# A change to a kernel

A Trainium2 kernel in raw Bass. Each change is traced through the code before it is run; then its result is given, and at the end why.

## The inputs

From the reference program:

~~~python
kernel_name = 'mk_flamingo_gated_d2_seqx_r4_b286a4'
~~~

The reference program's inputs, by name, type and shape:

~~~text
x: float32 [4, 1024, 256]
ctx_1024: float32 [4, 77, 256]
mask_BxS_ff1: float32 [4, 1024]
mask_BxS2_ik0: int32 [4, 77]
g_xattn: float32 [2]
g_ffn: float32 [2]
L0_xattn_Ws: float32 [256, 256]
L0_xattn_W: float32 [256, 256]
L0_xattn_w: float32 [256, 1]
L0_xattn_b: float32 [1, 256]
L0_xattn_Wcw: float32 [1, 256]
L0_xattn_bcw: float32 [1]
L0_xattn_Wcb: float32 [1, 256]
L0_xattn_bcb: float32 [1]
L0_ffn_W: float32 [256, 256]
L0_ffn_b: float32 [256]
L0_ffn_lora_down: float32 [4, 100]
L0_ffn_lora_up: float32 [50, 4]
L0_ffn_down_aux: float32 [100, 256]
L0_ffn_up_aux: float32 [256, 50]
L1_xattn_Wq: float32 [256, 256]
L1_xattn_bq: float32 [256]
L1_xattn_Wk: float32 [256, 256]
L1_xattn_bk: float32 [256]
L1_xattn_Wv: float32 [256, 256]
L1_xattn_bv: float32 [256]
L1_xattn_Wo: float32 [256, 256]
L1_xattn_bo: float32 [256]
L1_ffn_router_w: float32 [16, 256]
L1_ffn_bias: float32 [16]
L1_ffn_gate_w: float32 [16, 256, 256]
L1_ffn_up_w: float32 [16, 256, 256]
L1_ffn_down_w: float32 [16, 256, 256]
L1_ffn_sh_gate_w: float32 [256, 512]
L1_ffn_sh_up_w: float32 [256, 512]
L1_ffn_sh_down_w: float32 [512, 256]
~~~

## The kernel

This version passes the check below. Parts that the changes do not touch are left out, as marked.

~~~python
from contextlib import ExitStack
import numpy as np
import concourse.bass as bass
from concourse import mybir
F32 = mybir.dt.float32
F16 = mybir.dt.float16
I32 = mybir.dt.int32
ALU = mybir.AluOpType
ACT = mybir.ActivationFunctionType
AX = mybir.AxisListType.X
P = 128
D = 256
KC = D // P
B, S, TXT = 4, 1024, 77
TOK = 512
NT = TOK // P
STEPS = B * S // TOK
# ... lines 18 to 20 left out
PAIRS = HC * TXT
# ... lines 22 to 24 left out
GRP = -(-TXT // 4)
# ... lines 26 to 28 left out
NEG = -1e30
SCALE = 2.5
EPS = 1e-5
# ... lines 32 to 44 stand in the diff
        self.const, self.r, self.half = const, r, const % HALVES
    def at(self, per, k):
        return self.const * per + k if self.r is None else self.r * (2 * per) + (self.const * per + k)
    def batch_at(self, per, k):
        return self.batch() * per + k if self.r is None else self.r * per + (self.const // 2 * per + k)
    def batch(self):
        return self.const // 2 if self.r is None else self.r + self.const // 2
    def index(self):
        return self.const if self.r is None else self.r * 2 + self.const
class Chain:
    def __init__(self, eng, sem):
        self.eng, self.sem, self.n, self.per, self.at = eng, sem, 0, None, None
    def begin(self, at):
        self.at, self.n = at, 0
    def end(self):
        assert self.per in (None, self.n)
        self.per = self.n
    def link(self, ins):
        ins.then_inc(self.sem, 1)
        self.n += 1
        self.eng.wait_ge(self.sem, self.at(self.per or 0, self.n))
def build(nc, a, out):
    ctx = ExitStack()
    with ctx:
        ctx.enter_context(nc.allow_non_contiguous_dma(reason="small vectors and matrices, once"))
        def sb(name, shape, dt=F32):
            return ctx.enter_context(nc.sbuf_tensor(name, shape, dt))
        def sem(name):
            return ctx.enter_context(nc.semaphore(name))
# ... lines 74 to 76 left out
        down = sb("down", [P, 3, 2, KC, D], F16)
        W0h, W0l, W1h, W1l, Wqh, Wql, Wkh, Wkl, Wvh, Wvl, Woh, Wol = (
            sb(n, [P, KC, D], F16) for n in ("W0h", "W0l", "W1h", "W1l", "Wqh", "Wql",
                                             "Wkh", "Wkl", "Wvh", "Wvl", "Woh", "Wol"))
# ... lines 81 to 86 left out
        text_bias = sb("text_bias", [P, KC, B * TXT])
        scan_norm = sb("scan_norm", [P, 2, 2, NT])
        text_now = sb("text_now", [P, KC, TXT])
# ... lines 90 to 93 left out
        ctxT_hi, ctxT_lo = sb("ctxT_hi", [P, KC, B * TXT], F16), sb("ctxT_lo", [P, KC, B * TXT], F16)
        gains = sb("gains", [P, 4])
        bcol = sb("bcol", [P, KC])
# ... lines 97 to 106 left out
        xT_hi, xT_lo = sb("xT_hi", [P, KC, TOK], F16), sb("xT_lo", [P, KC, TOK], F16)
        eT_hi, eT_lo = sb("eT_hi", [P, 2, KC, TOK], F16), sb("eT_lo", [P, 2, KC, TOK], F16)
# ... lines 109 to 113 left out
        qT_hi, qT_lo = sb("qT_hi", [P, KC, TOK], F16), sb("qT_lo", [P, KC, TOK], F16)
# ... lines 115 to 121 left out
        hid_hi, hid_lo = sb("hid_hi", [P, 4, TOK], F16), sb("hid_lo", [P, 4, TOK], F16)
# ... lines 123 to 128 left out
        ctxT = work[:, 0:KC * B * TXT].rearrange("p (k t) -> p k t", k=KC)
# ... lines 130 to 149 left out
        rank_a = work[:, 0:512].bitcast(F16).rearrange("p (t e f) -> p t e f", t=NT, e=E)
        rank_b = work[:, 1024:1536].bitcast(F16).rearrange("p (t e f) -> p t e f", t=NT, e=E)
        rs = work[:, 2048:2048 + 11 * NT * E].rearrange("p (r t e) -> p r t e", r=11, t=NT)
# ... lines 153 to 160 stand in the diff
        psU = ctx.enter_context(nc.psum_tensor("psU", [P, 2, 512], F32))
        psY = ctx.enter_context(nc.psum_tensor("psY", [P, 2, D], F32))
        RHO = 2
        consts = sem("consts")
        x_loaded = sem("x_loaded")
        xscan_loaded = sem("xscan_loaded")
        stored = [sem("stored0"), sem("stored1")]
# ... lines 168 to 174 stand in the diff
            sem(n) for n in ("setup_pe", "setup_dve", "setup_act", "setup_chain", "pool_chain"))
        ctx8_ready, kv_ps, kv_hi, kv_lo, kv_chain = (
            sem(n) for n in ("ctx8_ready", "kv_ps", "kv_hi", "kv_lo", "kv_chain"))
        xn_scan, xT_scan, hi_scan, lo_scan = (sem(n) for n in ("xn_scan", "xT_scan", "hi_scan", "lo_scan"))
        feat_ready = sem("feat_ready")
# ... lines 180 to 185 left out
        h_ready = sem("h_ready")
        rho_part = sem("rho_part")
        rhoT_ready, rho_ps = sem("rhoT_ready"), sem("rho_ps")
        sm_sub, sm_exp = sem("sm_sub"), sem("sm_exp")
# ... lines 190 to 198 left out
        logit_ps, score_ready = sem("logit_ps"), sem("score_ready")
# ... lines 200 to 209 left out
        def expert(e, what):
            if e < E:
                return w256(a[f"L1_ffn_{what}_w"][e])
            s = e - E
            if what == "down":
# ... lines 215 to 231 stand in the diff
            if e >= 0:
                return ex, e
            return (Step(ex.const - 1, ex.r), e + EX) if ex.const else None
# ... lines 235 to 241 left out
        def kv_stage(i, sc, st):
            if st is None:
                return (sc, i - KV0) if sc and sc.const == 0 else (None, 0)
            return (st, i - KV) if st.half == 0 and st.const else (None, 0)
# ... lines 246 to 254 left out
        def _(sp):
            def load_x(st):
                if st.const:
                    sp.wait_ge(xn_ready, st.at(3, -2))
                sp.dma_start(xin[:, :, :], xv[st.index()]).then_inc(x_loaded, 16)
            def load_scan(st):
                if st.const:
                    sp.wait_ge(xn_scan, st.at(1, 0))
                sp.dma_start(xscan[:, :, :], xv[st.index()]).then_inc(xscan_loaded, 16)
            load_scan(Step(0))
            sp.dma_start(ctx_rows[0:TXT], a["ctx_1024"].rearrange("b t d -> t b d")).then_inc(text_loaded, 16)
            sp.dma_start(Ws, w256(a["L0_xattn_Ws"])).then_inc(text_loaded, 16)
            sp.dma_start(wcol[:, :], a["L0_xattn_w"].rearrange("(k p) o -> p (k o)", p=P)).then_inc(text_loaded, 16)
            sp.dma_start(bcol[:, :], a["L0_xattn_b"].rearrange("o (k p) -> p (k o)", p=P)).then_inc(text_loaded, 16)
            smalls = ["L0_xattn_W", "L0_ffn_W", "L1_xattn_Wk", "L1_xattn_Wv", "L1_xattn_Wq", "L1_xattn_Wo"]
            for n, name in enumerate(smalls):
                dst = small_stage[n].rearrange("p (k d) -> p k d", k=KC)
                sp.dma_start(dst, w256(a[name])).then_inc(small_loaded[n], 16)
            for n, name in enumerate(("Wcw", "Wcb")):
                sp.dma_start(wc_cols[:, n, :], a[f"L0_xattn_{name}"].rearrange("o (k p) -> p (o k)", p=P)).then_inc(wc_loaded, 16)
            for n, name in enumerate(("bcw", "bcb")):
                sp.dma_start(bc_row[:, n:n + 1], a[f"L0_xattn_{name}"].partition_broadcast(P)).then_inc(wc_loaded, 16)
            sp.dma_start(mask_int, a["mask_BxS2_ik0"].partition_broadcast(P)).then_inc(wc_loaded, 16)
            sp.dma_start(up_rows, a["L0_ffn_up_aux"].rearrange("(c p) u -> p c u", p=P)).then_inc(lora_loaded, 16)
            sp.dma_start(lora_dT[0:100], a["L0_ffn_lora_down"].rearrange("r d -> d r")).then_inc(lora_loaded, 16)
            sp.dma_start(lora_uT[0:4], a["L0_ffn_lora_up"].rearrange("u r -> r u")).then_inc(lora_loaded, 16)
            sp.dma_start(down_aux[0:100], a["L0_ffn_down_aux"]).then_inc(lora_loaded, 16)
            sp.dma_start(rw_rows[0:E], a["L1_ffn_router_w"].rearrange("e (k p) -> e k p", k=KC)).then_inc(lora_loaded, 16)
            for n, name in enumerate(("g_xattn", "g_ffn")):
                sp.dma_start(gains[:, 2 * n:2 * n + 2], a[name].partition_broadcast(P)).then_inc(rows_loaded, 16)
            for dst, name in ((bq, "L1_xattn_bq"), (bk, "L1_xattn_bk")):
                sp.dma_start(dst[:, :], a[name].rearrange("(k p) -> p k", p=P)).then_inc(rows_loaded, 16)
            for dst, name in ((b1_row, "L0_ffn_b"), (bo_row, "L1_xattn_bo"), (bv_row, "L1_xattn_bv"), (rbias, "L1_ffn_bias")):
# ... lines 288 to 318 stand in the diff
                    before = Step(ex.const - 1, ex.r)
                    sp.wait_ge(y_used, before.at(HID, HID))
# ... lines 321 to 336 stand in the diff
                sp.wait_ge(stored[h], 16 * B)
        @block.gpsimd
        def _(pool):
# ... lines 340 to 345 left out
            pool.wait_ge(text_loaded, 64)
            for k in range(KC):
                last = pool.tensor_tensor(wslide[:, k, 31:32], wslide[:, k, 31:32], wcol[:, k:k + 1], ALU.add)
            last.then_inc(consts, 1)
            cn.link(pool.memset(head_mask[:, :, :], 1.0))
            cn.link(pool.affine_select(out=head_mask[:, :, :], in_=head_mask[:, :, :], compare_op=ALU.is_ge, fill=0.0,
                                       base=0, pattern=[[-DH, HC], [0, TXT]], channel_multiplier=1))
            pool.affine_select(out=head_mask[:, :, :], in_=head_mask[:, :, :], compare_op=ALU.is_ge, fill=0.0,
                               base=DH - 1, pattern=[[DH, HC], [0, TXT]], channel_multiplier=-1).then_inc(consts, 1)
            cn.link(pool.memset(pair_mask[:, :, :, :], 1.0))
            cn.link(pool.affine_select(out=pair_mask[:, :, :, :], in_=pair_mask[:, :, :, :], compare_op=ALU.is_ge, fill=0.0,
                                       base=0, pattern=[[P, PCH], [-TXT, HC], [0, DH]], channel_multiplier=1))
            pool.affine_select(out=pair_mask[:, :, :, :], in_=pair_mask[:, :, :, :], compare_op=ALU.is_ge, fill=0.0,
                               base=TXT - 1, pattern=[[-P, PCH], [TXT, HC], [0, DH]], channel_multiplier=-1).then_inc(consts, 1)
            cn.link(pool.memset(head_sel[:, :, :, :], 0.0))
            pool.affine_select(out=head_sel[:, :, :, :], in_=head_sel[:, :, :, :], compare_op=ALU.not_equal, fill=1.0,
                               base=0, pattern=[[-HC, KC], [-1, HC], [0, TXT]], channel_multiplier=1).then_inc(consts, 1)
# ... lines 363 to 368 left out
            pool.memset(peakT[:, :], 0.0).then_inc(consts, 1)
            def slot(i, sc, st, ex):
# ... lines 371 to 377 stand in the diff
                if kst and 0 <= k0 < KVN:
                    for n in range(2 * k0, min(2 * (k0 + 1), 9)):
                        pool.wait_ge(kv_hi, kst.batch_at(9, n + 1))
                        lo, hi, src = kv_parts(n)
                        pool.tensor_tensor(lo, src, hi, ALU.subtract).then_inc(kv_lo, 1)
                if st is None:
                    return
                for m in range(2 * PCH):
                    if i == SCORE_SLOTS[m]:
# ... lines 387 to 393 stand in the diff
                for n, (lh, ll, rh, rl) in enumerate(terms):
                    pe.matmul(out_, lh, rh, start=n == 0, stop=False)
# ... lines 396 to 401 left out
            pe.wait_ge(text_loaded, 64)
            for b in range(B):
                for k in range(KC):
                    last = turn(psG[:, k, b * TXT:(b + 1) * TXT], ctx_rows[0:TXT, b, k * P:(k + 1) * P], TXT)
            last.then_inc(setup_pe, 1)
            pe.wait_ge(setup_dve, 1)
            for c in range(KC):
                for k in range(KC):
                    last = pe.matmul(psU[:, c, 0:B * TXT], Ws[:, k, c * P:(c + 1) * P], ctxT[:, k, :],
                                     start=k == 0, stop=k == KC - 1)
            last.then_inc(setup_pe, 1)
            def setup_rest():
                pe.wait_ge(wc_loaded, 80)
                for n in range(2):
                    for k in range(KC):
                        last = pe.matmul(psG[:, n, 0:B * TXT], wc_cols[:, n, k:k + 1].to_broadcast([P, P]), ctxT[:, k, :],
                                         start=k == 0, stop=k == KC - 1)
                last.then_inc(setup_pe, 1)
                pe.wait_ge(lora_loaded, 80)
                for c in range(2):
                    pe.transpose(psY[0:50, 0, c * P:(c + 1) * P], up_rows[:, c, :], ident[:, :])
                for k in range(KC):
                    turn(psY[:, 1, 128 + k * E:128 + (k + 1) * E], rw_rows[0:E, k, :], E)
                pe.matmul(psF[0:4, 2, 0:D], lora_dT[0:100, :], down_aux[0:100, :], start=True, stop=True).then_inc(setup_pe, 1)
                pe.wait_ge(setup_dve, 4)
                pe.matmul(psF[0:50, 2, 0:D], lora_uT[0:4, 0:50], lora1[0:4, :], start=True, stop=True).then_inc(setup_pe, 1)
                pe.wait_ge(setup_dve, 5)
                pe.wait_ge(small_loaded[1], 16)
                wnat = small_stage[1].rearrange("p (o d) -> p o d", o=2)
                for k in range(KC):
                    pe.matmul(psU[:, k, 0:D], lora2[0:50, k * P:(k + 1) * P], up_auxT[0:50, :], start=True, stop=False)
                    for o in range(2):
                        last = pe.matmul(psU[:, k, o * P:(o + 1) * P], wnat[:, o, k * P:(k + 1) * P], ident[:, :],
                                         start=False, stop=o == 1)
                last.then_inc(setup_pe, 1)
            def gate_up(ex, q):
# ... lines 438 to 440 left out
                if ex.const == 0 and f == 0:
                    pe.wait_ge(split_done, 3 * e + 2)
# ... lines 443 to 448 left out
            def down_half(ex, e, hf):
# ... lines 450 to 454 left out
                for t in (2 * hf, 2 * hf + 1):
                    last = product(psY[:, t % 2], [(hid_hi[:, (2 * e + f) % 4, t * P:(t + 1) * P],
                                                    hid_lo[:, (2 * e + f) % 4, t * P:(t + 1) * P],
                                                    down[:, e % 3, 0, f], down[:, e % 3, 1, f]) for f in range(2)])
# ... lines 459 to 464 left out
            def rho_set(st, g, c):
                js = range(min(4, TXT - 4 * g))
                pe.wait_ge(h_ready, st.at(2 * TXT, 8 * g + (c + 1) * len(js)))
                for j in js:
                    n = 8 * g + c * len(js) + j
# ... lines 470 to 482 stand in the diff
                    for c in range(KC):
# ... lines 484 to 489 stand in the diff
                            if st.const == 0:
                                pe.wait_ge(consts, 2)
                            else:
# ... lines 493 to 499 stand in the diff
                    due = halves_at(ex, i)
                    if due:
# ... lines 502 to 504 left out
                if sc:
                    scan(i, sc)
                kst, k0 = kv_stage(i, sc, st)
# ... lines 508 to 514 stand in the diff
                        if n >= 2:
                            pe.wait_ge(kv_hi, kst.batch_at(9, n - 1))
                        if n < 4:
# ... lines 518 to 526 left out
                                                                      Wvh[:, k, :], Wvl[:, k, :]) for k in range(KC)])
                        last.then_inc(kv_ps, 1)
                if st is None:
# ... lines 530 to 547 stand in the diff
                    pe.wait_ge(lo_ready, st.at(8, 2))
                    for t in range(NT):
                        last = product(psF[:, t // 2, t % 2 * D:t % 2 * D + D],
                                       [(xT_hi[:, k, t * P:(t + 1) * P], xT_lo[:, k, t * P:(t + 1) * P],
# ... lines 552 to 554 left out
                if i == LN3T:
                    pe.wait_ge(xn_ready, st.at(3, 2))
                    transpose_x(xT_ps)
                if i == QPROJ:
                    pe.wait_ge(lo_ready, st.at(8, 4))
                    for c in range(KC):
                        product(psF[:, c], [(Wqh[:, k, c * P:(c + 1) * P], Wql[:, k, c * P:(c + 1) * P],
                                             xT_hi[:, k], xT_lo[:, k]) for k in range(KC)]).then_inc(q_ps, 1)
# ... lines 563 to 613 left out
                if i == WO:
                    pe.wait_ge(lo_ready, st.at(8, 6))
                    for t in range(NT):
                        last = product(psF[:, t // 2, t % 2 * D:t % 2 * D + D],
                                       [(xT_hi[:, k, t * P:(t + 1) * P], xT_lo[:, k, t * P:(t + 1) * P],
# ... lines 619 to 621 left out
                if i == LN4T:
                    pe.wait_ge(xn_ready, st.at(3, 3))
                    transpose_x(xT_ps)
                if i == ROUTE:
                    pe.wait_ge(lo_ready, st.at(8, 8))
                    for t in range(NT):
                        last = product(psF[:, 0, t * E:(t + 1) * E],
# ... lines 629 to 635 stand in the diff
        def _(act):
            def high_half(dst, ready, per, n, st, done):
# ... lines 638 to 649 stand in the diff
                        js = range(min(4, TXT - 4 * g))
                        if s >= 2:
                            act.wait_ge(rho_part, st.at(SETS, s - 1))
                        for j in js:
                            n = 8 * g + c * len(js) + j
                            act.activation(tanh_tiles[:, n % HRING], feat[:, c], ACT.Tanh,
                                           bias=text_now[:, c, 4 * g + j:4 * g + j + 1]).then_inc(h_ready, 1)
            def slot(i, sc, st, ex):
                if sc:
                    scan(i, sc)
                if ex:
                    if i % 3 > 0:
                        q = 2 * (i // 3) + i % 3 - 1
                        act.wait_ge(g_done, ex.at(HID, q + 1))
                        if q >= 4 or ex.const:
# ... lines 665 to 667 left out
                        act.copy(hid_hi[:, q % 4], tile3[:, q % 3]).then_inc(ghi_done, 1)
                    if i % 3 < 2:
                        q = 2 * (i // 3) + i % 3
                        act.wait_ge(gu_ps, ex.at(HID, q + 1))
                        if q >= 3 or ex.const:
                            act.wait_ge(glo_done, ex.at(HID, q - 2))
# ... lines 674 to 681 stand in the diff
                    act.wait_ge(sm_sub, st.at(1, 1))
                    act.activation(sm[:, 2], sm[:, 1], ACT.Exp).then_inc(sm_exp, 1)
                if i == FILM:
# ... lines 685 to 688 left out
                if i == LN2T:
                    high_half(xT_hi, xT_ps, 8, 0, st, hi_ready)
                if i == LN3T:
                    high_half(xT_hi, xT_ps, 8, 1, st, hi_ready)
                if i == QPROJ:
                    for c in range(KC):
                        act.wait_ge(q32_ready, st.at(2, c + 1))
                        act.copy(qT_hi[:, c], xn_t[:, c]).then_inc(q_hi, 1)
# ... lines 697 to 706 left out
                if i == OT:
                    high_half(xT_hi, xT_ps, 8, 2, st, hi_ready)
                if i == LN4T:
                    if st.const >= 2:
                        act.wait_ge(gu_ps, st.at(HID, -HID))
                    high_half(eT_hi[:, st.half], xT_ps, 8, 3, st, hi_ready)
                if i == ROUTE:
# ... lines 714 to 720 stand in the diff
            su.begin(lambda per, k: k)
            fr = Chain(dve, front_chain)
            sn = Chain(dve, scan_chain)
            kv = Chain(dve, kv_chain)
            def split(ch, hi, lo, src):
                ch.link(dve.tensor_copy(hi, src))
                return dve.tensor_tensor(lo, src, hi, ALU.subtract)
# ... lines 728 to 743 stand in the diff
                    d = dst.rearrange("p (j i) -> p i j", j=4)
                    op(d[:, 0:whole, :], src[:, 0:4 * whole].rearrange("p (i j) -> p i j", j=4))
                    su.link(op(d[:, whole, 0:TXT - 4 * whole], src[:, 4 * whole:TXT]))
                dve.wait_ge(setup_pe, 3)
                dve.wait_ge(wc_loaded, 80)
                for b in range(B):
                    for n, dst in enumerate((coef_w, coef_b)):
                        by_slot(dst[:, b], psG[:, n, b * TXT:(b + 1) * TXT], lambda d, s: dve.tensor_copy(d, s))
                    by_slot(text_mask[:, b], mask_int[:, b],
                            lambda d, s: dve.tensor_scalar(d, s, 1.0, -NEG, ALU.subtract, ALU.mult))
                dve.wait_ge(setup_pe, 4)
                dve.tensor_copy(up_auxT[0:50, :], psY[0:50, 0, :])
                split(su, RWh[:, :, :], RWl[:, :, :], psY[:, 1, 128:128 + KC * E].rearrange("p (k e) -> p k e", k=KC))
                dve.tensor_copy(lora1[0:4, :], psF[0:4, 2, 0:D]).then_inc(setup_dve, 1)
                dve.wait_ge(setup_pe, 5)
                dve.tensor_copy(lora2[0:50, :], psF[0:50, 2, 0:D]).then_inc(setup_dve, 1)
                for n, (hi, lo) in ((2, (Wkh, Wkl)), (3, (Wvh, Wvl)), (4, (Wqh, Wql)), (5, (Woh, Wol))):
                    dve.wait_ge(small_loaded[n], 16)
                    split(su, hi[:, :, :], lo[:, :, :], small_stage[n].rearrange("p (k d) -> p k d", k=KC))
                dve.wait_ge(setup_pe, 6)
                split(su, W1h[:, :, :], W1l[:, :, :], psU[:, :, 0:D]).then_inc(setup_dve, 1)
                dve.wait_ge(setup_act, 1)
                dve.wait_ge(rows_loaded, 128)
                dve.tensor_scalar(b1_row[:, :], b1_row[:, :], gains[:, 2:3], None, ALU.mult)
                dve.tensor_scalar(bo_row[:, :], bo_row[:, :], gains[:, 1:2], None, ALU.mult)
                dve.tensor_scalar(bq[:, :], bq[:, :], float(DH) ** -0.5, None, ALU.mult)
                su.link(dve.memset(combine[:, :, :, E:EX], 0.5))
                su.link(dve.tensor_scalar(combine[:, :, :, E:EX], combine[:, :, :, E:EX], gains[:, 3:4], None, ALU.mult))
                dve.wait_ge(consts, 9)
            def split_expert(n):
                e, what = staged[n]
                dve.wait_ge(stage_loaded[n % 3], 16 * (n // 3 + 1))
                if what == "down":
                    if e >= 4:
                        dve.wait_ge(down_stored[e % 4], 32 * (e // 4))
                    hi, lo, src = hid_hi[:, e % 4], hid_lo[:, e % 4], stage[n % 3]
                else:
                    hi, lo = (gate_hi, gate_lo) if what == "gate" else (up_hi, up_lo)
                    hi, lo, src = hi[:, e], lo[:, e], stage[n % 3].rearrange("p (k d) -> p k d", k=KC)
                split(su, hi, lo, src).then_inc(split_done, 1)
            def moments(ch, src, norm):
                mean = norm[:, 0]
                for t in range(NT):
                    last = dve.bn_stats(stats[:, t, :], src[:, t, :])
                ch.link(last)
                dve.tensor_tensor(mean, stats[:, :, 1], stats[:, :, 4], ALU.add)
                dve.tensor_tensor(dif[:, :], stats[:, :, 1], stats[:, :, 4], ALU.subtract)
                ch.link(dve.tensor_tensor(veps[:, :], stats[:, :, 2], stats[:, :, 5], ALU.add))
                dve.tensor_scalar(mean, mean, 0.5, None, ALU.mult)
                dve.tensor_tensor(dif[:, :], dif[:, :], dif[:, :], ALU.mult)
                ch.link(dve.tensor_scalar(veps[:, :], veps[:, :], 1.0 / D, EPS, ALU.mult, ALU.add))
                ch.link(dve.scalar_tensor_tensor(out=veps[:, :], in0=dif[:, :], scalar=0.25, in1=veps[:, :],
                                                 op0=ALU.mult, op1=ALU.add))
            def inverse_root(ch, rstd):
                ch.link(dve.tensor_scalar(rstd.bitcast(I32), veps[:, :].bitcast(I32), -0.5, 1597463007.0,
                                          ALU.mult, ALU.add))
# ... lines 800 to 811 left out
            def low_half(hi, lo, ready, per, n, st, done):
                for c in range(KC):
                    dve.wait_ge(ready, st.at(per, 2 * n + c + 1))
                    dve.tensor_tensor(lo[:, c], psF[:, c], hi[:, c], ALU.subtract).then_inc(done, 1)
# ... lines 816 to 825 left out
            def route(part, st):
                score, biased = rs[:, 1], rs[:, 2]
                by = biased.rearrange("p t (g n) -> p t g n", g=NG)
                if part == 0:
                    dve.wait_ge(score_ready, st.at(1, 1))
# ... lines 831 to 860 left out
            def choose(st, score):
# ... lines 862 to 864 left out
                fr.link(dve.tensor_reduce(total, rs[:, 9], AX, ALU.add))
                fr.link(dve.tensor_scalar(total, total, 1e-20, None, ALU.add))
# ... lines 867 to 870 left out
            def add_y(ex, e, hf):
# ... lines 872 to 874 left out
                for t in (2 * hf, 2 * hf + 1):
                    xt = x[:, ex.half, t]
# ... lines 877 to 904 stand in the diff
                    due = halves_at(ex, i)
                    if due:
                        add_y(*due)
                    if k < 2:
                        q = 2 * e + k
                        dve.wait_ge(tanh_done, ex.at(HID, q + 1))
                        dve.scalar_tensor_tensor(out=tile3[:, q % 3], in0=tile3[:, q % 3], scalar=1.0, in1=psG[:, k],
                                                 op0=ALU.add, op1=ALU.mult).then_inc(v_done, 1)
                        dve.wait_ge(v_done, ex.at(HID, q + 1))
                        dve.tensor_tensor(tile3[:, q % 3], tile3[:, q % 3], psU[:, k], ALU.mult).then_inc(g_done, 1)
# ... lines 915 to 918 left out
                if sc:
                    scan(i, sc)
                kst, k0 = kv_stage(i, sc, st)
# ... lines 922 to 929 left out
                if kst and 0 <= k0 < KVN:
                    for n in range(2 * k0, min(2 * (k0 + 1), 9)):
                        lo, hi, tmp = kv_parts(n)
                        dve.wait_ge(kv_ps, kst.batch_at(9, n + 1))
                        if n >= 2:
                            dve.wait_ge(kv_lo, kst.batch_at(9, n - 1))
# ... lines 936 to 946 left out
                        dve.tensor_copy(hi, tmp).then_inc(kv_hi, 1)
# ... lines 948 to 953 left out
                if i == SOFT:
# ... lines 955 to 959 left out
                    dve.tensor_tensor(sm[:, 1], sm[:, 0], smax[:, :].unsqueeze(2).to_broadcast([P, NT, SL]),
                                      ALU.subtract).then_inc(sm_sub, 1)
# ... lines 962 to 1004 left out
                if i == QPROJ:
                    for c in range(KC):
                        dve.wait_ge(q_ps, st.at(2, c + 1))
                        dve.tensor_scalar(xn_t[:, c], psF[:, c], float(DH) ** -0.5, bq[:, c:c + 1], ALU.mult,
                                          ALU.add).then_inc(q32_ready, 1)
                    for c in range(KC):
                        dve.wait_ge(q_hi, st.at(2, c + 1))
                        dve.tensor_tensor(qT_lo[:, c], xn_t[:, c], qT_hi[:, c], ALU.subtract).then_inc(q_lo, 1)
# ... lines 1013 to 1035 left out
                if i == OT:
                    low_half(xT_hi, xT_lo, hi_ready, 8, 2, st, lo_ready)
                if i == WO:
                    for j in range(2):
                        dve.wait_ge(wo_ps, st.at(2, j + 1))
                        xj = xs[:, 2 * j:2 * j + 2].rearrange("p t d -> p (t d)")
                        last = dve.scalar_tensor_tensor(out=xj, in0=psF[:, j], scalar=gains[:, 1:2], in1=xj,
                                                        op0=ALU.mult, op1=ALU.add)
                    fr.link(last)
                if i == LN4T:
                    low_half(eT_hi[:, st.half], eT_lo[:, st.half], hi_ready, 8, 3, st, lo_ready)
                if ROUTE <= i < SLOTS:
# ... lines 1048 to 1054 stand in the diff
          "L0_xattn_Ws", "L0_xattn_W", "L0_xattn_w", "L0_xattn_b", "L0_xattn_Wcw", "L0_xattn_bcw",
          "L0_xattn_Wcb", "L0_xattn_bcb", "L0_ffn_W", "L0_ffn_b", "L0_ffn_lora_down", "L0_ffn_lora_up",
          "L0_ffn_down_aux", "L0_ffn_up_aux", "L1_xattn_Wq", "L1_xattn_bq", "L1_xattn_Wk", "L1_xattn_bk",
# ... lines 1058 to 1060 left out
def kernel(**inputs):
# ... lines 1062 to 1069 left out
    out = nc.dram_tensor("out_x", (B, S, D), F32, kind="ExternalOutput").ap()
# ... lines 1071 to 1073 left out
~~~

## The check

Each version is built for the chip and then run in the instruction-level simulator with its race detector on. The run must end, and the outputs must be finite and agree with the reference within bounds. A version can fail by a data race, a semaphore race, a deadlock, NaN or inf, wrong values, a read of memory that it has not written, or a refusal by the build. The simulator fills memory that was never written with NaN and refuses most reads of bytes that still belong to an earlier tile.

## Change 1, to the kernel above

~~~diff
--- before.py
+++ after.py
@@ -32,13 +32,15 @@
 HRING = 8
 SETS = 2 * GRP
 SLOTS = 3 * EX
-LN1, LN1T, FEAT = 0, 3, 5
+NORM1, NORM1T, FEAT = 0, 3, 5
+PRELUDE = SLOTS - 1 - FEAT
 SOFT, FILM, KV, KVN, X1, LN2, LN2T, LIN, LN3, LN3T, QPROJ, PEAK, PEAKT, SCORES, PV, OT, WO, LN4, LN4T, ROUTE = (
     1, 4, 7, 5, 8, 9, 12, 14, 15, 18, 20, 22, 30, (31, 36), (35, 41), 42, 44, 45, 48, 50)
 PEAK_SLOTS = [PEAK + u for u in range(NT * KC)]
 SCORE_SLOTS = [first + k // 2 for first in SCORES for k in range(PCH)]
-BUSY = (SCORES[0], SCORES[0] + 1, SCORES[1], SCORES[1] + 1, OT, LN4T)
-TANH_SLOTS = [i for i in range(7, 53) if i not in BUSY]
+BUSY = (LN2T, LN3T, QPROJ, SCORES[0], SCORES[0] + 1, SCORES[0] + 2, SCORES[1], SCORES[1] + 1, OT, LN4T,
+        PRELUDE + NORM1T)
+TANH_SLOTS = [i for i in range(1, SLOTS - 2) if i not in BUSY]
 KV0 = 20
 class Step:
     def __init__(self, const, r=None):
@@ -153,8 +155,10 @@
         xn_t = xn[:, :, :].rearrange("p a b -> p (a b)").rearrange("p (c t) -> p c t", c=2)
         xn_o = xn[:, :, :].rearrange("p t (c h d) -> p c t h d", c=KC, h=HC)
         stage = [tile3[:, n, :] for n in range(3)]
-        stage2 = down[:, :, :, :, :].rearrange("p r a b c -> p r (a b c)")
-        small_stage = stage + [stage2[:, n, :].bitcast(F32) for n in range(3)]
+        stage += [down[:, n].rearrange("p a b c -> p (a b c)").bitcast(F32) for n in range(3)]
+        small_stage = [t[:, h].rearrange("p k t -> p (k t)").bitcast(F32) for t in (eT_hi, eT_lo) for h in range(2)]
+        small_stage += [t[:, :, :].rearrange("p k t -> p (k t)").bitcast(F32) for t in (qT_hi, qT_lo)]
+        RING = len(stage)
         down_tmp = [(hid_hi, hid_lo, n) for n in range(4)]
         psF = ctx.enter_context(nc.psum_tensor("psF", [P, 3, 512], F32))
         psG = ctx.enter_context(nc.psum_tensor("psG", [P, 2, 512], F32))
@@ -168,7 +172,7 @@
         text_loaded, wc_loaded, lora_loaded, rows_loaded = (
             sem(n) for n in ("text_loaded", "wc_loaded", "lora_loaded", "rows_loaded"))
         small_loaded = [sem(f"small_loaded{n}") for n in range(6)]
-        stage_loaded = [sem(f"stage_loaded{n}") for n in range(3)]
+        stage_loaded = [sem(f"stage_loaded{n}") for n in range(RING)]
         split_done = sem("split_done")
         down_stored = [sem(f"down_stored{n}") for n in range(4)]
         setup_pe, setup_dve, setup_act, setup_chain, pool_chain = (
@@ -215,17 +219,22 @@
                 return w256(a["L1_ffn_sh_down_w"][s * D:(s + 1) * D, :])
             return w256(a[f"L1_ffn_sh_{what}_w"][:, s * D:(s + 1) * D])
         staged = [(e, what) for e in range(EX) for what in ("gate", "up", "down")]
-        def run(eng, slot):
+        def run(eng, prelude, slot):
             def side_by_side(sc, mi, ex):
                 for i in range(SLOTS):
                     slot(i, sc, mi, ex)
+                    if prelude and sc and i >= PRELUDE and not (sc.const == STEPS - 1 and sc.r is None):
+                        prelude(i - PRELUDE, Step(sc.const + 1, sc.r))
+            if prelude:
+                for j in range(FEAT + 1):
+                    prelude(j, Step(0))
             side_by_side(Step(0), None, None)
             side_by_side(Step(1), Step(0), None)
             side_by_side(Step(2), Step(1), Step(0))
-            side_by_side(Step(3), Step(2), Step(1))
             with eng.Fori(0, STEPS // 2 - 2) as r:
+                side_by_side(Step(3, r), Step(2, r), Step(1, r))
                 side_by_side(Step(4, r), Step(3, r), Step(2, r))
-                side_by_side(Step(5, r), Step(4, r), Step(3, r))
+            side_by_side(Step(STEPS - 1), Step(STEPS - 2), Step(STEPS - 3))
             side_by_side(None, Step(STEPS - 1), Step(STEPS - 2))
             side_by_side(None, None, Step(STEPS - 1))
         def earlier(ex, e):
@@ -288,31 +297,29 @@
                 sp.dma_start(dst[:, :], a[name].partition_broadcast(P)).then_inc(rows_loaded, 16)
             load_scan(Step(1))
             load_x(Step(0))
-            sp.wait_ge(setup_dve, 6)
-            for n in range(len(staged) + 3):
-                if n >= 3:
-                    sp.wait_ge(split_done, n - 2)
-                    e, what = staged[n - 3]
+            for n in range(len(staged) + RING):
+                if n >= RING:
+                    sp.wait_ge(split_done, n - RING + 1)
+                    e, what = staged[n - RING]
                     if what == "down":
                         src = down_tmp[e % 4]
                         sp.dma_start(down_dram[e, :, 0:TOK], src[0][:, e % 4, :]).then_inc(down_stored[e % 4], 16)
                         sp.dma_start(down_dram[e, :, TOK:2 * TOK], src[1][:, e % 4, :]).then_inc(down_stored[e % 4], 16)
                 if n < len(staged):
                     e, what = staged[n]
-                    sp.dma_start(stage[n % 3].rearrange("p (k d) -> p k d", k=KC), expert(e, what)).then_inc(stage_loaded[n % 3], 16)
+                    sp.dma_start(stage[n % RING].rearrange("p (k d) -> p k d", k=KC), expert(e, what)).then_inc(stage_loaded[n % RING], 16)
             for n in range(4):
                 sp.wait_ge(down_stored[n], 32 * len(range(n, EX, 4)))
             def load_down(st, e):
                 if e < 3:
-                    if st.const > 0 or st.r is not None:
+                    if st.const:
                         sp.wait_ge(y_ps, st.at(HID, 2 * (e - 3) + 2))
                 else:
                     sp.wait_ge(y_ps, st.at(HID, 2 * (e - 3) + 2))
                 sp.dma_start(down[:, e % 3].rearrange("p a b c -> p (a b c)"), down_dram[e]).then_inc(down_loaded[e % 3], 16)
-            def rest(ex, scan=True):
-                if scan:
-                    sc = Step(ex.const + 2, ex.r)
-                    load_scan(sc)
+            def rest(ex, load_next_scan=True, load_middle=True):
+                if load_next_scan:
+                    load_scan(Step(ex.const + 3, ex.r))
                 for e in range(3):
                     load_down(ex, e)
                 if ex.const:
@@ -321,16 +328,17 @@
                     sp.dma_start(ov[before.index()], x[:, before.half]).then_inc(stored[before.half], 16)
                 for e in range(3, EX):
                     load_down(ex, e)
-                    if e == 6 and scan:
-                        load_x(sc)
+                    if e == 6 and load_middle:
+                        load_x(Step(ex.const + 2, ex.r))
+            load_scan(Step(2))
             load_x(Step(1))
             rest(Step(0))
-            rest(Step(1))
             with sp.Fori(0, STEPS // 2 - 2) as r:
+                rest(Step(1, r))
                 rest(Step(2, r))
-                rest(Step(3, r))
-            rest(Step(STEPS - 2), scan=False)
-            rest(Step(STEPS - 1), scan=False)
+            rest(Step(STEPS - 3), load_next_scan=False)
+            rest(Step(STEPS - 2), load_next_scan=False, load_middle=False)
+            rest(Step(STEPS - 1), load_next_scan=False, load_middle=False)
             sp.wait_ge(y_used, STEPS * HID)
             sp.dma_start(ov[STEPS - 1], x[:, 1]).then_inc(stored[1], 16)
             for h in range(2):
@@ -371,7 +379,7 @@
                 if ex and i % 3 > 0:
                     q = 2 * (i // 3) + i % 3 - 1
                     pool.wait_ge(ghi_done, ex.at(HID, q + 1))
-                    if q >= 4 or ex.const or ex.r is not None:
+                    if q >= 4 or ex.const:
                         pool.wait_ge(y_ps, ex.at(HID, 2 * (q // 2) - 2))
                     pool.tensor_tensor(hid_lo[:, q % 4], tile3[:, q % 3], hid_hi[:, q % 4], ALU.subtract).then_inc(glo_done, 1)
                 kst, k0 = kv_stage(i, sc, st)
@@ -387,7 +395,7 @@
                         k, rows = m % PCH, ROWS[m % PCH]
                         pool.wait_ge(p_hi_ready, st.at(2 * PCH, m + 1))
                         pool.tensor_tensor(p_lo[0:rows, k], p32[0:rows, m % 2], p_hi[0:rows, k], ALU.subtract).then_inc(p_lo_ready, 1)
-            run(pool, slot)
+            run(pool, None, slot)
         @block.tensor
         def _(pe):
             def product(out_, terms):
@@ -470,13 +478,15 @@
                     last = pe.matmul(psF[32 * j:32 * j + 32, RHO, :], wslide[:, c, 31 - g:63 - g], tanh_tiles[:, n % HRING],
                                      start=g == 0 and c == 0, stop=c == 1 and 4 * (g + 1) + j >= TXT)
                 last.then_inc(rho_part, 1)
-            def scan(i, st):
-                if i == LN1T:
+            def prelude(j, st):
+                if j == NORM1T:
                     pe.wait_ge(xn_scan, st.at(1, 1))
-                    if st.const:
-                        pe.wait_ge(sm_sub, st.at(1, 0))
+                    if st.const == 1:
+                        pe.wait_ge(kv_hi, 9)
+                    if st.const >= 2:
+                        pe.wait_ge(score_ready, st.at(1, -1))
                     transpose_x(xT_scan)
-                if i == FEAT:
+                if j == FEAT:
                     if st.const == 0:
                         pe.wait_ge(setup_dve, 3)
                     pe.wait_ge(lo_scan, st.at(2, 2))
@@ -484,6 +494,7 @@
                         last = product(psF[:, c], [(W0h[:, k, c * P:(c + 1) * P], W0l[:, k, c * P:(c + 1) * P],
                                                     xT_hi[:, k], xT_lo[:, k]) for k in range(KC)])
                     last.then_inc(feat_ps, 1)
+            def scan(i, st):
                 for s in range(SETS):
                     if i == TANH_SLOTS[s] + 1:
                         if s == 0:
@@ -493,7 +504,7 @@
                                 pe.wait_ge(rhoT_ready, st.at(1, 0))
                         rho_set(st, s // 2, s % 2)
             def slot(i, sc, st, ex):
-                if sc and sc.const == 0 and i == FEAT + 1:
+                if sc and sc.const == 0 and i == 0:
                     setup_rest()
                 if ex:
                     k = i % 3
@@ -508,7 +519,10 @@
                 if kst and 0 <= k0 < KVN:
                     if k0 == 0:
                         pe.wait_ge(ctx8_ready, kst.batch_at(1, 1))
-                        pe.wait_ge(feat_ready, kst.at(1, 2) if kst.const else 1)
+                        if kst.const:
+                            pe.wait_ge(sm_sub, kst.at(1, 1))
+                        else:
+                            pe.wait_ge(feat_ready, 2)
                     flat_hi = ctx8_hi.rearrange("p k h t -> p k (h t)")
                     flat_lo = ctx8_lo.rearrange("p k h t -> p k (h t)")
                     for n in range(2 * k0, min(2 * (k0 + 1), 9)):
@@ -530,18 +544,18 @@
                     return
                 if i == SOFT:
                     pe.wait_ge(rhoT_ready, st.at(1, 1))
-                    if st.const:
+                    if st.const < STEPS - 1:
+                        pe.wait_ge(feat_ready, st.at(2, 4))
+                    else:
                         pe.wait_ge(score_ready, st.at(1, 0))
-                    else:
-                        pe.wait_ge(kv_hi, 9)
                     for t in range(NT):
                         last = turn(psF[:, 0, t * P:(t + 1) * P], rhoT[:, t * P:(t + 1) * P])
                     last.then_inc(rho_ps, 1)
                 if i == LN2T:
                     if st.half == 0 and st.const:
                         pe.wait_ge(kv_hi, st.batch_at(9, 9))
-                    elif st.const < STEPS - 1:
-                        pe.wait_ge(feat_ready, st.at(1, 2))
+                    else:
+                        pe.wait_ge(sm_sub, st.at(1, 1))
                     pe.wait_ge(xn_ready, st.at(3, 1))
                     transpose_x(xT_ps)
                 if i == LIN:
@@ -629,7 +643,7 @@
                                        [(eT_hi[:, st.half, k, t * P:(t + 1) * P], eT_lo[:, st.half, k, t * P:(t + 1) * P],
                                          RWh[:, k, :], RWl[:, k, :]) for k in range(KC)])
                     last.then_inc(logit_ps, 1)
-            run(pe, slot)
+            run(pe, prelude, slot)
             for e, hf in last_halves:
                 down_half(Step(STEPS - 1), e, hf)
         @block.scalar
@@ -638,12 +652,15 @@
                 for c in range(KC):
                     act.wait_ge(ready, st.at(per, 2 * n + c + 1))
                     act.copy(dst[:, c], psF[:, c]).then_inc(done, 1)
+            def prelude(j, st):
+                if j == NORM1T:
+                    high_half(xT_hi, xT_scan, 2, 0, st, hi_scan)
             def scan(i, st):
                 for s in range(SETS):
                     if i == TANH_SLOTS[s]:
                         g, c = s // 2, s % 2
                         if s == 0:
-                            act.wait_ge(feat_ready, st.at(1, 1))
+                            act.wait_ge(feat_ready, st.at(2, 2))
                             if st.const == 0:
                                 act.wait_ge(rows_loaded, 128)
                                 act.activation(gains[:, :], gains[:, :], ACT.Tanh).then_inc(setup_act, 1)
@@ -674,8 +691,6 @@
                         else:
                             act.wait_ge(split_done, len(staged))
                         act.activation(tile3[:, q % 3], psG[:, q % 2], ACT.Tanh, scale=0.5).then_inc(tanh_done, 1)
-                if sc and i == LN1T:
-                    high_half(xT_hi, xT_scan, 2, 0, sc, hi_scan)
                 if st is None:
                     return
                 if i == SOFT + 1:
@@ -714,7 +729,7 @@
                     act.wait_ge(logit_ps, st.at(1, 1))
                     act.activation(rs[:, 0], psF[:, 0, 0:NT * E].rearrange("p (t e) -> p t e", t=NT), ACT.Tanh,
                                    scale=0.5).then_inc(score_ready, 1)
-            run(act, slot)
+            run(act, prelude, slot)
         @block.vector
         def _(dve):
             su = Chain(dve, setup_chain)
@@ -728,16 +743,17 @@
             su.link(dve.memset(coef_w[:, :, :], 0.0))
             su.link(dve.memset(coef_b[:, :, :], 0.0))
             su.link(dve.memset(text_mask[:, :, :], -3e38))
-            dve.wait_ge(setup_pe, 1)
-            su.link(dve.tensor_copy(ctxT, psG[:, :, 0:B * TXT]))
-            split(su, ctxT_hi[:, :, :], ctxT_lo[:, :, :], ctxT).then_inc(setup_dve, 1)
-            dve.wait_ge(setup_pe, 2)
-            dve.wait_ge(text_loaded, 64)
-            for c in range(KC):
-                last = dve.tensor_scalar(text_bias[:, c, :], psU[:, c, 0:B * TXT], bcol[:, c:c + 1], None, ALU.add)
-            last.then_inc(setup_dve, 1)
-            dve.wait_ge(small_loaded[0], 16)
-            split(su, W0h[:, :, :], W0l[:, :, :], small_stage[0].rearrange("p (k d) -> p k d", k=KC)).then_inc(setup_dve, 1)
+            def setup_text():
+                dve.wait_ge(setup_pe, 1)
+                su.link(dve.tensor_copy(ctxT, psG[:, :, 0:B * TXT]))
+                split(su, ctxT_hi[:, :, :], ctxT_lo[:, :, :], ctxT).then_inc(setup_dve, 1)
+                dve.wait_ge(setup_pe, 2)
+                dve.wait_ge(text_loaded, 64)
+                for c in range(KC):
+                    last = dve.tensor_scalar(text_bias[:, c, :], psU[:, c, 0:B * TXT], bcol[:, c:c + 1], None, ALU.add)
+                last.then_inc(setup_dve, 1)
+                dve.wait_ge(small_loaded[0], 16)
+                split(su, W0h[:, :, :], W0l[:, :, :], small_stage[0].rearrange("p (k d) -> p k d", k=KC)).then_inc(setup_dve, 1)
             def setup_rest():
                 def by_slot(dst, src, op):
                     whole = TXT // 4
@@ -877,28 +893,30 @@
                     last = dve.scalar_tensor_tensor(out=xt, in0=psY[:, t % 2], scalar=combine[:, ex.half, t, e:e + 1],
                                                     in1=xt, op0=ALU.mult, op1=ALU.add)
                 last.then_inc(y_used, 1)
-            def scan(i, st):
-                if i == 0:
+            def prelude(j, st):
+                if j == NORM1:
                     sn.begin(st.at)
-                if i == LN1:
-                    sn.link(dve.tensor_copy(text_now[:, :, :], text_bias[:, :, bass.ds(st.batch() * TXT, TXT)]))
                     dve.wait_ge(xscan_loaded, st.at(16, 16))
                     moments(sn, xscan, scan_norm[:, st.half])
-                if i == LN1 + 1:
+                if j == NORM1 + 1:
                     normalise(sn, xscan, scan_norm[:, st.half], xn_scan)
-                if i == LN1T:
+                    if st.const == 0:
+                        setup_text()
+                if j == NORM1T:
                     low_half(xT_hi, xT_lo, hi_scan, 2, 0, st, lo_scan)
-                if i == FEAT:
+                if j == FEAT:
+                    if st.const:
+                        dve.wait_ge(h_ready, st.at(2 * TXT, 0))
                     dve.wait_ge(feat_ps, st.at(1, 1))
                     dve.tensor_copy(feat[:, :, :], psF[:, 0:KC]).then_inc(feat_ready, 1)
-                if st.const == 0 and i == FEAT + 1:
-                    setup_rest()
-                if st.const == 0 and i > FEAT + 1:
-                    n0 = FEAT + 2
-                    for n in range(len(staged) * (i - n0) // (SLOTS - n0), len(staged) * (i + 1 - n0) // (SLOTS - n0)):
+                    dve.tensor_copy(text_now[:, :, :], text_bias[:, :, bass.ds(st.batch() * TXT, TXT)]).then_inc(feat_ready, 1)
+                    sn.end()
+            def scan(i, st):
+                if st.const == 0:
+                    if i == 0:
+                        setup_rest()
+                    for n in range(len(staged) * i // (SLOTS - 3), min(len(staged) * (i + 1) // (SLOTS - 3), len(staged))):
                         split_expert(n)
-                if i == SLOTS - 1:
-                    sn.end()
             def slot(i, sc, st, ex):
                 if ex:
                     e, k = i // 3, i % 3
@@ -1048,7 +1066,7 @@
                     route(i - ROUTE, st)
                 if i == SLOTS - 1:
                     fr.end()
-            run(dve, slot)
+            run(dve, prelude, slot)
             for e, hf in last_halves:
                 add_y(Step(STEPS - 1), e, hf)
 INPUTS = ["x", "ctx_1024", "mask_BxS2_ik0", "g_xattn", "g_ffn",
~~~

### Trace

1. Hunks in order.
- h1 (32): renames NORM1/NORM1T, adds PRELUDE = SLOTS-1-FEAT, new BUSY and TANH_SLOTS.
- h2 (153): `stage` grows from 3 tiles of tile3 to 6 with `down[:, n]`; small_stage moves to eT_hi, eT_lo, qT_hi, qT_lo; RING = len(stage).
- h3 (168): stage_loaded gets RING semaphores.
- h4 (215): `run` takes a prelude; loop steps shift by one.
- h5, h6 (288, 321): SP staging uses `n % RING`, drops the wait on setup_dve 6; loads of xscan one step earlier.
- h7, h8 (371, 387): the pool's y_ps condition and its `run` call.
- h9 to h14 (470 to 629): PE prelude, setup_rest at i == 0, new psF guards.
- h15 to h18 (638 to 714): ACT high_half in the prelude, feat_ready.at(2, 2).
- h19 (728): DVE setup_text.
- h20, h21 (877, 1048): DVE prelude, text_now, spread of split_expert.

2. Slot tables. SETS = 2*20 = 40. The old table, range(7, 53), has 46 entries less 6, which is 40. ROUTE = 50 and the old upper end of 53 fit EX = 18 and SLOTS = 54 (the line of EX is left out). The new range is 1..51, 51 entries. BUSY is 12, 18, 20, 31, 32, 33, 36, 37, 42, 48 and PRELUDE+3 = 51, which is 11 entries, all in range. 51-11 = 40. The last tanh slot is 50 and its rho_set is at 51. Every set has a slot.

3. Sizes of the staging tiles. `down[:, n]` holds 2*KC*D = 1024 fp16, or 512 fp32, the same as a [KC, D] fp32 matrix. Each half of eT_hi holds KC*TOK = 1024 fp16, again 512 fp32; qT_hi likewise. The shapes fit.

4. Loop steps. STEPS = 8, so r is 0 and 1. Triples: (0,-,-), (1,0,-), (2,1,0), then r=0: (3,2,1), (4,3,2); r=1: (5,4,3), (6,5,4); then (7,6,5), (-,7,6), (-,-,7). Preludes run for 0, then 1..7 at the end of passes 0..6. The pass of Step(7) skips it. Each step appears once in each role. SP's rest covers 0, (1,2), (3,4), 5, 6, 7, with load_scan for 3..6 in the loop plus 7? rest(Step(0)) loads scan 3, r=0 loads 4 and 5, r=1 loads 6 and 7. Complete.

5. psF between passes. Does the prelude's transpose at slot 51 overwrite logits? For prelude step p >= 2 it waits score_ready for p-1, and pass p-1 routes step p-2, whose score brings the count to p-1. ACT has read the logits. Next pass, SOFT of step k waits feat_ready 2k+4, both increments of step k+1. Closed.

6. feat and text_now. DVE waits h_ready at 154*p before overwriting either, so every tanh of step p-1 is finished. ACT then waits 2p+2, after both copies. Closed.

7. Startup order. PE waits setup_dve 1 before `run`. DVE reaches setup_text at j == 1 after moments and normalise of Step(0), which need xscan, SP's first load. setup_dve then goes to 1, 2, 3; PE FEAT waits 3. PE setup_rest and DVE setup_rest both stand at i == 0. DVE there waits setup_act 1, which ACT gives at slot 1 after feat_ready 2; both of those increments precede setup_rest on DVE. psF bank 2, used by lora, is read by DVE before setup_dve 5, which PE awaits before any rho_set. No cycle here.

8. Dropped wait on setup_dve 6. It protected small matrices in the stage tiles. They now lie in eT and qT, whose first printed writers are QPROJ and LN4T of Step(0) in pass 1, after DVE has run setup_rest. Whether hidden setup views also sit there is in left-out lines. Nothing printed objects.

9. The ring itself: who consumes stage? SP writes:
`sp.dma_start(stage[n % RING]..., expert(e, what)).then_inc(stage_loaded[n % RING], 16)`
DVE consumes in split_expert:
`dve.wait_ge(stage_loaded[n % 3], 16 * (n // 3 + 1))`, then `stage[n % 3]`.
Is this function altered by some hunk? The hunk at 728 ends in setup_rest at `def by_slot`, and the next begins at 877. The offset is +16 on both sides of the gap (728 to 743 is +15, that hunk adds one line; 877 to 893 is +16). So split_expert keeps 3.

10. By hand with RING = 6. SP issues loads 0..5 at once: stage_loaded[0..5] all reach 16. Load n >= 6 waits `split_done >= n - 5`.
- DVE split 0, 1, 2: need stage_loaded[0], [1], [2] >= 16. Met; split_done = 3.
- SP: load 6 needs 1, load 7 needs 2, load 8 needs 3 (after storing staged[2]). They raise stage_loaded[0], [1], [2] to 32.
- DVE split 3: needs stage_loaded[0] >= 32. Met by load 6, so it reads staged[6], expert 2's gate, in place of expert 1's gate. Wrong data, yet ordered. Splits 4 and 5 take loads 7 and 8 likewise; split_done = 6.
- SP: loads 9, 10, 11 need 4, 5, 6. They go to stage_loaded[3..5], which reach 32.
- DVE split 6: needs stage_loaded[0] >= 16*(6//3+1) = 48. Only load 12 can supply it, as 12 % 6 = 0.
- SP load 12 waits `split_done >= 12 - 6 + 1 = 7`, which is split 6's own increment.
SP and DVE wait on each other for ever.

11. Can any other producer break the cycle? stage_loaded is incremented only by SP's staging loads, and split_done only by split_expert. The down stores raise down_stored alone. When does it happen? DVE runs split n in slot i for n from 54*i//51 to 54*(i+1)//51; split 6 falls in slot 6 of pass 0 (54*7//51 = 7). That is long before any output.

12. Does a race come before it? Load 6 into stage[0] waits split_done 1, given by the subtract of split 0, the second reader. Two loads of `stage_loaded[0]` are never in flight together, since load 6 follows the consumption of load 0. The Trainium skill (DMA page) says a full count of 16 means all data landed, so 32 is met only when load 6 has landed. Split 3 reads finished bytes. down_stored[0] has two stores, and expert 4's split, which would wait for it, is never reached. No race arises on this path.

13. Weighing. The wrong expert weights of splits 3 to 5 come first in time but are finite and are judged only at an output that never arrives. The mutual wait of split 6 and load 12 is certain on every schedule. The slot tables, loop steps and psF guards hold where printed. Forecast: the run hangs in pass 0, with DVE waiting for stage_loaded[0] at 48 and SP for split_done at 7.

Verdict before the run: it deadlocks (chance of passing: 2 in 100).

### Result

The version deadlocked.

~~~text
DeadlockException: Deadlock detected!
simulate(): machine quiescent with 41 timeline(s) still parked — deadlock:
  core 0 I-107: parked on SemWait { wait: SyncWait { sync_type: semaphore, id: 121, ant_name: Some("split_done"), wait_mode: sem_ge_imm, wait_value: Some(7), wait_reg: None }, receive_overhead_ns: 0 }
  core 0 I-11613: parked on SemWait { wait: SyncWait { sync_type: semaphore, id: 148, ant_name: Some("rho_part"), wait_mode: sem_ge_imm, wait_value: Some(18), wait_reg: None }, receive_overhead_ns: 8 }
  core 0 I-14921: parked on SemWait { wait: SyncWait { sync_type: semaphore, id: 115, ant_name: Some("stage_loaded0"), wait_mode: sem_ge_imm, wait_value: Some(48), wait_reg: None }, receive_overhead_ns: 7 }
[cut]
~~~

## Trying a fix

Steps 9 and 10 found this fault. The cut message shows both ends: `stage_loaded0` at 48 is the DVE's wait before split 6, and `split_done` at 7 is SP's before load 12. The repair must give `split_expert` the ring of `RING` for semaphore, count and both sources.

~~~diff
--- before.py
+++ after.py
@@ -789,12 +789,12 @@
             def split_expert(n):
                 e, what = staged[n]
-                dve.wait_ge(stage_loaded[n % 3], 16 * (n // 3 + 1))
+                dve.wait_ge(stage_loaded[n % RING], 16 * (n // RING + 1))
                 if what == "down":
                     if e >= 4:
                         dve.wait_ge(down_stored[e % 4], 32 * (e // 4))
-                    hi, lo, src = hid_hi[:, e % 4], hid_lo[:, e % 4], stage[n % 3]
+                    hi, lo, src = hid_hi[:, e % 4], hid_lo[:, e % 4], stage[n % RING]
                 else:
                     hi, lo = (gate_hi, gate_lo) if what == "gate" else (up_hi, up_lo)
-                    hi, lo, src = hi[:, e], lo[:, e], stage[n % 3].rearrange("p (k d) -> p k d", k=KC)
+                    hi, lo, src = hi[:, e], lo[:, e], stage[n % RING].rearrange("p (k d) -> p k d", k=KC)
                 split(su, hi, lo, src).then_inc(split_done, 1)
             def moments(ch, src, norm):
~~~

Split 6 now waits for 32 on `stage_loaded[0]`, which load 6 supplies after split 0. All 54 splits take their own matrix, and SP reaches `load_down` only after `split_done` 54, so the staging halves in `down` are free by then. No tile or semaphore is added. The remaining risk is a fault the hang hid in later passes, mainly an alias in left-out lines of eT, qT or `work`; the printed guards hold, so passing is likely. Chance of passing: 85 in 100.

The patched version passed the check.

The pass confirms that the cycle is gone and that the outputs agree with the reference; the patched version was not run on a chip. The patch cures the fault and gives up nothing of the change: the six-tile ring stays, and no other printed line still uses the old modulus on `stage`. The forecast's 54 splits rest on `EX`, which is left out.

## Why change 1 failed

The rule comes from the code: for each item of a ring, the consumer must read the tile that the producer fills and wait for the semaphore and the count that this load supplies, or for a count that implies this load has landed. Here the producer indexes both by `RING`, so the consumer must use `RING` as well. Before the change both sides used 3, and that kept each split on its own load. A chip would hang too, since the waits cannot be satisfied; the Trainium skill's page on debugging hangs lists unsatisfiable semaphore waits as a cause. That is not run.

The trace in hindsight. The forecast was right. Steps 9 to 11 decided it.

DVE never waits for `stage_loaded[3]` to `[5]`, and load 9 waits only for `split_done` 4. The reported result is the deadlock. In the patched version split 3 waits for load 3.

Step 1 counts the hunks wrongly: the diff has 20, the ACT group (638 to 714) is three hunks, h15 to h17, and the DVE hunks 728, 877 and 1048 are h18 to h20. Nothing later rests on that count. In step 4 the phrase "load_scan for 3..6 in the loop" is wrong, as the loop loads 4 to 7, which the step's own next sentence puts right.

Steps 2 and 11 rest on EX = 18, which is left out. Step 8 leaves hidden views open; the patched version settles that for the check.

To carry over. When a change alters the depth of a ring, check that the consumer's tile index, semaphore index and expected count use the same modulus as the producer, then run both by hand past the first wrap.
